# A change to a kernel

A Trainium2 kernel in raw Bass. Each change is traced through the code before it is run; then its result is given, and at the end why.

## The inputs

From the reference program:

~~~python
kernel_name = 'mk_conv_preact_d4_conv_nchw256_r4_dbd8c4'
~~~

The reference program's inputs, by name, type and shape:

~~~text
x: float32 [8, 64, 56, 56]
L0_conv_w1: float32 [12, 64]
L0_conv_b1: float32 [12]
L0_conv_w2: float32 [576, 12]
L0_conv_b2: float32 [576]
L0_conv_ws: float32 [9, 64]
L0_conv_bs: float32 [9]
L0_conv_fn_std: float32 [576]
L1_conv_Wq: float32 [8, 64]
L1_conv_bq: float32 [8]
L1_conv_Wk: float32 [8, 64]
L1_conv_bk: float32 [8]
L1_conv_Wv: float32 [64, 64]
L1_conv_bv: float32 [64]
L2_conv_weight: float32 [64, 64, 3, 3]
L2_conv_bias: float32 [64]
L3_conv_q_w: float32 [16, 64]
L3_conv_k_w: float32 [16, 64]
L3_conv_v_w: float32 [64, 64]
~~~

## The kernel

This version passes the check below. Parts that the changes do not touch are left out, as marked.

~~~python
from contextlib import ExitStack
import concourse.bass as bass
from concourse import mybir
F32 = mybir.dt.float32
F32R = mybir.dt.float32r
BF16 = mybir.dt.bfloat16
ALU = mybir.AluOpType
ACT = mybir.ActivationFunctionType
X = mybir.AxisListType.X
ds = bass.ds
B, C, H, W = 8, 64, 56, 56
P = 2 * C
GROUPS = B // 2
HW = H * W
ROWS = 8
CH = ROWS * W
NJ = HW // CH
PW = W + 2
PADDED = PW * (H + 2) + 4
TAPS = 9
MID = 12
CR = 8
DK = 16
GAIN_OVER_K = float(2.0 ** 0.5) / 3
THRESHOLD = 0.05
# ... lines 26 to 51 stand in the diff
FRONT_ROOT = 16
# ... lines 53 to 87 stand in the diff
def key_rows(j):
    return min(QC, HW - j * QC)
def pool_sums_upto(j):
    return sum(1 for i in range(max(j, 1) + 1) if i not in DVE_SUMS)
def dve_sums_upto(j):
# ... lines 93 to 100 stand in the diff
            return ctx.enter_context(nc.sbuf_tensor(name, shape, dt))
        def sem(name):
            return ctx.enter_context(nc.semaphore(name))
        xin = sb("xin", [P, HW])
        xw = sb("xw", [P, HW])
# ... lines 106 to 108 left out
        xnf = sb("xnf", [P, HW])
# ... lines 110 to 114 left out
        identb = sb("identb", [P, P], BF16)
        ones = sb("ones", [P, C])
# ... lines 117 to 135 left out
        sfs = sb("sfs", [SP2, 6, NSP * 2])
        wsm = sb("wsm", [P, 3])
        sfp = sb("sfp", [SP2, NSP, 3, PITCH], BF16)
# ... lines 139 to 153 stand in the diff
        accP = sb("accP", [QC, 2, CH])
# ... lines 155 to 163 stand in the diff
        PS = ctx.enter_context(nc.psum_tensor("PS", [P, 8, 512], F32))
        small = PS[:, 7, :]
        ACCB = 4
        OB = 6
        FB = 4
# ... lines 169 to 175 stand in the diff
            return t[:, ds(off, n * PW)].rearrange("p (r w) -> p r w", w=PW)[:, :, 0:W]
        def rows(ap):
            return ap.rearrange("p (r w) -> p r w", w=W)
        def wcol(name):
            return wz[:, COLS[name][0]:COLS[name][1]]
        def v(name, n=P):
            return vec[0:n, VEC[name][0]:VEC[name][1]]
        identf = cs[:, CST["ident"][0]:CST["ident"][1]]
# ... lines 184 to 192 left out
        cleared = sem("memory_cleared")
# ... lines 194 to 203 left out
        xn_ready = [sem(f"xn_ready_{i}") for i in range(4)]
# ... lines 205 to 229 left out
        xh_ready = sem("xh_ready")
        xl_ready = sem("xl_ready")
# ... lines 232 to 242 stand in the diff
        v_ready = sem("v_ready")
        mx_ready = sem("max_scores_ready")
        mx_free = sem("max_bank_free")
        mxstep = sem("max_split_step")
        negm = sem("negmax_parts_ready")
        mrow_ps = sem("max_rows_in_psum")
        mrow = sem("max_rows_ready")
        st_ready = sem("scores_ready")
        exp_done = sem("exp_done")
        pv_done = sem("pv_done")
        psum_pool = sem("exps_summed_by_pool")
        psum_dve = sem("exps_summed_by_dve")
        ocopy = sem("output_copied")
        d_ready = sem("denominators_ready")
        recip = sem("reciprocals_ready")
# ... lines 258 to 261 left out
        block = ctx.enter_context(nc.Block())
        @block.sync
        def _(sp):
            sp.dma_start(xin[:, :], x[0]).then_inc(x_loaded, 16)
            few, sel = COLS["conv"][0], CST["sel"][0]
            for dst, src in ((cs[:, 0:sel], cst[:, 0:sel]), (vec[:, :], vectors), (wz[:, 0:few], weights[:, 0:few])):
                sp.dma_start(dst, src).then_inc(w_loaded, 16)
# ... lines 269 to 307 stand in the diff
            nc.vector.memset(mhalf[:, :], -0.5)
            nc.vector.memset(phalf[:, :], 0.5)
            nc.vector.memset(ones[:, :], 1.0)
# ... lines 311 to 317 stand in the diff
                dve.wait_ge(w_loaded, 3 * 16)
                nc.vector.reduce_sum(wsm[:, 0:2], wsv, X)
                nc.vector.reduce_sum(wsm[:, 2:3], v("bs"), X).then_inc(consts, 1)
# ... lines 321 to 323 left out
                nc.vector.scalar_tensor_tensor(out=v("bs"), in0=wsm[:, 2:3].to_broadcast([P, TAPS]),
                                               scalar=-1.0 / TAPS, in1=v("bs"), op0=ALU.mult,
                                               op1=ALU.add).then_inc(consts, 1)
# ... lines 327 to 421 left out
            def group(g, more):
# ... lines 423 to 479 left out
                for j in range(NJ):
                    dve.wait_ge(xn_ready[2], NJ * g + j + 1)
                    nc.vector.tensor_tensor(pad_rows(xl, ROWS * j + 1, ROWS, 1), pad_rows(xnp, ROWS * j + 1, ROWS, 1),
                                            pad_rows(xh, ROWS * j + 1, ROWS, 1).bitcast(F32),
                                            ALU.subtract).then_inc(xl_ready, 1)
                for j in range(NJ):
                    c = slice(j * CH, (j + 1) * CH)
                    dve.wait_ge(conv_ready, NJ * g + j + 1)
                    nc.vector.scalar_tensor_tensor(out=xw[:, c], in0=PS[:, j, 0:CH], scalar=v("bc"), in1=xw[:, c],
                                                   op0=ALU.add, op1=ALU.add).then_inc(l2_done, 1)
                    if j:
                        dve.wait_ge(l2_done, NJ * g + j)
# ... lines 492 to 523 stand in the diff
                        dve.wait_ge(fin_done, sidx + 1)
                    ins = nc.vector.reciprocal(Rr[:, i * QUART:(i + 1) * QUART], PS[:, 7, i * QUART:(i + 1) * QUART])
                    if i == 3:
                        ins.then_inc(recip, 1)
                def front_at(j):
                    if j == 0:
                        front_stats(g + 1)
                    elif j == 3:
                        squares(g + 1, 0, front)
                    elif j == 4:
                        var_eps(g + 1, 0, front)
                    elif j == 6:
                        front_bias(g + 1)
                    elif j == 8:
                        front_mid(g + 1)
                    elif j == 15:
                        front_sum_squares(g + 1)
                    elif j == 18:
                        front_parts(g + 1)
                    elif j == 19:
# ... lines 544 to 570 stand in the diff
                            else:
# ... lines 572 to 589 stand in the diff
            centre_weights()
            squares(0, 0, front)
            var_eps(0, 0, front)
# ... lines 593 to 602 left out
        @block.scalar
        def _(act):
# ... lines 605 to 611 stand in the diff
            def padded(t, j):
                return pad_rows(t, ROWS * j + 1, ROWS, 1)
            def load_table(func):
                nc.scalar.activation(junk[:, 0:1], ones[:, 0:1], func)
            def front_normalise(g, j):
                if j == 0:
                    act.wait_ge(gn_nb[0], g + 1)
                normalise_chunk(padded(xnp, j), xin, j, xn_ready[0])
            def front_root(g):
                act.wait_ge(sfvar_ready, g + 1)
                nc.scalar.activation(sfs[:, 4, :], sfs[:, 2, :], ACT.Sqrt, scale=1.0 / (TAPS - 1)).then_inc(sfsd_ready, 1)
            def front_spatial_filter(g, j):
                act.wait_ge(sft_ready, NJ * g + j + 1)
                nc.scalar.activation(rows(SF[:, j * CH:(j + 1) * CH]), pad_rows(sTb[0:3 * PITCH, j % 2, :], 0, ROWS),
                                     ACT.Copy).then_inc(SF_ready, 1)
            def group(g, more):
# ... lines 628 to 632 left out
                for j in range(NJ):
# ... lines 634 to 638 left out
                    nc.scalar.activation(att[:, j % 2, :], PS[:, 3 + j % 3, 0:CH], ACT.Sigmoid,
                                         bias=uc[:, 1:2]).then_inc(att_ready, 1)
                act.wait_ge(gn_nb[2], g + 1)
                for dst, j, done in ([(xh, 0, xh_ready), (xh, 1, xh_ready), (xnp, 0, xn_ready[2]), (xnp, 1, xn_ready[2])]
                                     + [(dst, j, done) for j in range(2, NJ)
# ... lines 644 to 721 stand in the diff
            for j in range(NJ):
                front_spatial_filter(0, j)
            with act.Fori(0, GROUPS - 1) as g:
                group(g, True)
            group(GROUPS - 1, False)
        @block.gpsimd
        def _(pool):
            pool.sem_inc(psum_pool, POOL_SUMS)
# ... lines 730 to 741 stand in the diff
            def channel_root(g):
                pool.wait_ge(yvar_ready, g + 1)
                nc.gpsimd.tensor_tensor(ys[:, 4:5], ys[:, 3:4], phalf[:, :], ALU.pow).then_inc(ysd_ready, 1)
            def group(g, more):
                with pool.Fori(0, NJ) as j:
# ... lines 747 to 749 left out
                    nc.gpsimd.tensor_tensor(pu[:, 0, :], prod[:, 1, :], prod[:, 3, :], ALU.add).then_inc(pool_step, 1)
                    pool.wait_ge(pool_step, POOL_STEPS * (k + 1) + 1)
                    nc.gpsimd.tensor_tensor(pu[:, 1, :], pu[:, 0, :], xin[:, ds(j * CH, CH)], ALU.add).then_inc(pool_step, 1)
# ... lines 753 to 758 left out
                    nc.gpsimd.tensor_tensor(pu[:, 2, :], pu[:, 0, :], prod[:, 7, :], ALU.add).then_inc(pooltaps, 1)
                power(g, 1)
                for j in range(NJ):
                    c = slice(j * CH, (j + 1) * CH)
                    pool.wait_ge(gated_ready, NJ * g + j + 1)
                    nc.gpsimd.tensor_tensor(xw[:, c], xw[:, c], gated[:, j % 2, :], ALU.add).then_inc(l1_done, 1)
                power(g, 2)
                power(g, 3)
                def finish(sidx, s):
                    pool.wait_ge(ocopy, sidx + 2)
                    pool.wait_ge(recip, sidx + 2)
                    nc.gpsimd.tensor_tensor(fin[:, :], Osb[:, :], Rr[:, :], ALU.mult).then_inc(fin_step, 1)
# ... lines 771 to 786 stand in the diff
                                pool.wait_ge(d_ready, sidx + 1)
# ... lines 788 to 800 stand in the diff
            with pool.Fori(0, GROUPS - 1) as g:
                group(g, True)
            group(GROUPS - 1, False)
        @block.tensor
        def _(pe):
            mm = nc.tensor.matmul
            pe.sem_inc(tap_added, PE_TAPS)
            pe.sem_inc(l0_done, 2)
# ... lines 809 to 815 stand in the diff
            def pair_var(g, layer, bank):
                pe.wait_ge(gn_sq[layer], g + 1)
                mm(bank[:, 1:2], pair, sq[:, :], start=True, stop=True).then_inc(gn_pv[layer], 1)
            def front_mid(g):
                pe.wait_ge(pooled_ready, 2 * g + 1)
                mm(front[0:2 * MID, 2:3], wcol("w1"), pooled[:, 0:1], start=True, stop=True).then_inc(mid_ready, 1)
            def front_channel_filter(g):
                pe.wait_ge(y1_ready, g + 1)
                for t in range(TAPS):
                    last = mm(small[:, 8 + t:9 + t], wcol("w2")[0:2 * MID, t * P:(t + 1) * P], y1[:, :],
                              start=True, stop=True)
                last.then_inc(y_ready, 1)
            def front_spatial_filter(g, j):
                pe.wait_ge(xn_ready[0], NJ * g + j + 1)
                for i in range(4 * j, 4 * j + 4):
                    last = mm(PS[0:SP2, SFB, i * PART:(i + 1) * PART], xnp[:, (2 * i + 1) * PW + 1:(2 * i + 3) * PW + 1],
                              wcol("ws"), start=True, stop=True)
                if j == NJ - 1:
                    last.then_inc(sfT_ready, 1)
# ... lines 835 to 844 left out
            def group(g, more):
# ... lines 846 to 880 left out
                for j in range(NJ):
# ... lines 882 to 888 left out
                    mm(PS[:, 3 + j % 3, 0:CH], U[:, :], xnj, start=True, stop=True).then_inc(l1_ps, 1)
                pair_stats(2)
                def convolve(j, need):
                    for src, ready in ((xh, xh_ready), (xl, xl_ready)):
                        pe.wait_ge(ready, NJ * g + need)
                        for t in range(TAPS):
                            last = mm(PS[:, j, 0:CH], wt[:, t * P:(t + 1) * P],
                                      pad_rows_at(src, j * (ROWS * PW) + (t // 3) * PW + t % 3, ROWS),
                                      start=(src is xh and t == 0), stop=(src is xl and t == TAPS - 1))
                    last.then_inc(conv_ready, 1)
                with pe.Fori(0, NJ - 1) as j:
# ... lines 900 to 935 stand in the diff
                    for h in range(2):
                        mm(PS[C * h:C * h + C, 7, 0:CH], ones[:, :], accP[:, h, :], start=True, stop=False)
                        last = mm(PS[C * h:C * h + C, 7, 0:CH], ones[:, :], accD[:, h, :], start=False, stop=True)
                    last.then_inc(d_ready, 1)
                def front_at(j):
                    if j == 2:
                        pair_mean(g + 1, 0, front)
                    elif j == 3:
                        pair_var(g + 1, 0, front)
                    elif j == 7:
                        front_mid(g + 1)
                    elif j == 16:
                        pe.wait_ge(recip, NJ * g + NJ)
                        front_channel_filter(g + 1)
                    if FRONT_SF <= j < FRONT_SF + NJ:
                        front_spatial_filter(g + 1, j - FRONT_SF)
# ... lines 952 to 1016 stand in the diff
            front_mid(0)
            for j in range(NJ):
                front_spatial_filter(0, j)
# ... lines 1020 to 1033 left out
    for part in range(3):
# ... lines 1035 to 1039 left out
def kernel(**inputs):
# ... lines 1041 to 1046 left out
    def put(name, block, at, row):
        col = COLS[name][0] + at
        arrays["weights"][row:row + block.shape[0], col:col + block.shape[1]] = block
    def put_vector(name, row, block):
        arrays["vectors"][row:row + block.shape[0], VEC[name][0]:VEC[name][1]] = block
    w2 = a["L0_conv_w2"].reshape(C, TAPS, MID)
    wc = a["L2_conv_weight"].reshape(C, C, TAPS)
    for h in range(2):
        put("w1", a["L0_conv_w1"].T, MID * h, C * h)
        put("ws", a["L0_conv_ws"].T, TAPS * h, C * h)
# ... lines 1057 to 1064 stand in the diff
            put("conv", wc[:, :, t].T, t * P + C * h, C * h)
        put_vector("b2", C * h, a["L0_conv_b2"].reshape(C, TAPS))
        put_vector("fn", C * h, a["L0_conv_fn_std"].reshape(C, TAPS))
# ... lines 1068 to 1081 left out
~~~

## The check

Each version is built for the chip and then run in the instruction-level simulator with its race detector on. The run must end, and the outputs must be finite and agree with the reference within bounds. A version can fail by a data race, a semaphore race, a deadlock, NaN or inf, wrong values, a read of memory that it has not written, or a refusal by the build. The simulator fills memory that was never written with NaN and refuses most reads of bytes that still belong to an earlier tile.

## Change 1, to the kernel above

~~~diff
--- before.py
+++ after.py
@@ -26,26 +26,23 @@
 SP2 = 2 * PW
 NSP = H // 2
 PART = 2 * TAPS
-SPREADS = 12
 PITCH = 32
 QC = 128
 NQ = -(-HW // QC)
-KROWS = 6 * DK
-QUART = CH // 4
+KROWS = 50
+MROW = 32
 BLK = 128
 HWQ = -(-HW // BLK) * BLK
-EARLY_TILES = 2
+QUART = CH // 4
+STEPS = NQ * NJ
 FINISH_STEP = 3
-TILES = 2 * NJ
-PAIR_TILES = 7 * TILES
-GROUP_TILES = (NJ // 2) * PAIR_TILES
-FIRST_TILES = 4 * TILES
-PSLOTS = 5
+FIRST_PAIRS = 4 * NJ
+PAIRS = 21 * NJ
+PSLOTS = 7
 TAP_BANKS = 3
 PE_TAPS = TAPS // 2 + 1
 POOL_STEPS = 3
 DVE_SUMS = (3, 7, 11, 15, 19, 23, 24)
-TURN = 7
 FRONT_XN = 7
 FRONT_SF = 8
 FRONT_TR = (20, 20, 21, 22, 23, 24, 24)
@@ -53,35 +50,28 @@
 TO_ACCP = 5
 SPLIT_STEP = 19
 ROWS_STEP = 21
-FREE7 = range(8, SPLIT_STEP)
-DENSITY = [2] * 3 + [1.5] * 5 + [2.4] * 12 + [1.6, 0.3, 1.6, 2.2, 2.2]
-def plan_tiles():
-    plan, steps, held = [], [], {4: 0, 5: 0, 7: 0}
-    early = 3 * TILES
-    for span, tiles in ((range(0, SPLIT_STEP + 1), early),
-                        (range(SPLIT_STEP + 1, NQ + SPLIT_STEP + 1), PAIR_TILES - early)):
-        total = sum(DENSITY[i % NQ] for i in span)
-        done = 0
-        for i in span:
-            steps += [i] * (round(tiles * (done + DENSITY[i % NQ]) / total) - round(tiles * done / total))
-            done += DENSITY[i % NQ]
-    for i, step in enumerate(steps):
-        banks = (4, 5, 7) if step % NQ in FREE7 else (4, 5)
-        bank = min(banks, key=lambda b: held[b])
-        plan.append((step, bank, held[bank]))
-        held[bank] = i + 1
+def plan_pairs():
+    plan, at = [], 0
+    for block, end in ((3, 20), (4, 45), (3, 70), (4, 95), (3, 120), (4, 145)):
+        weight = [0.5 if 3 <= k % NQ < 7 else 1.0 for k in range(at, end)]
+        done = 0.0
+        for k, w in zip(range(at, end), weight):
+            n = round(block * NJ * (done + w) / sum(weight)) - round(block * NJ * done / sum(weight))
+            plan += [k] * n
+            done += w
+        at = end
     return plan
-PLAN = plan_tiles()
+PLAN = plan_pairs()
 COLS = {}
 _at = 0
-for _name, _n in (("w1", 2 * MID), ("ws", PART), ("wv", P), ("wk", 2 * CR), ("qk3", 4 * DK), ("wv3", P),
+for _name, _n in (("w1", 2 * MID), ("ws", PART), ("wv", P), ("wk", 2 * CR), ("wq3", P), ("wk3", P), ("wv3", P),
                   ("w2", TAPS * P), ("wq", P), ("conv", TAPS * P)):
     COLS[_name] = (_at, _at + _n)
     _at += _n
 WCOLS = _at
 VEC = {"b2": (0, 9), "fn": (9, 18), "b1": (18, 19), "bk": (19, 20), "bq": (20, 21), "bv": (21, 22),
-       "bc": (22, 23), "bs": (23, 32)}
-VCOLS = 32
+       "bc": (22, 23), "bs": (23, 32), "qlow": (32, 33), "klow": (33, 34), "kone": (34, 35)}
+VCOLS = 36
 CST = {"ident": (0, P), "pair": (P, 2 * P), "half": (2 * P, 3 * P), "half8": (3 * P, 4 * P),
        "sel": (4 * P, (4 + TAPS) * P)}
 CCOLS = (4 + TAPS) * P
@@ -93,8 +83,8 @@
     return sum(1 for i in range(j + 1) if i in DVE_SUMS)
 POOL_SUMS = pool_sums_upto(NQ - 1)
 NDVE = len(DVE_SUMS)
-def tiles_at(step):
-    return [i for i, (at, _, _) in enumerate(PLAN) if at == step]
+def pairs_at(k):
+    return [i for i, at in enumerate(PLAN) if at == k]
 def build(nc, x, weights, vectors, cst, out):
     with ExitStack() as ctx:
         def sb(name, shape, dt=F32):
@@ -139,15 +129,13 @@
         km = sb("km", [2 * CR, 2])
         uc = sb("uc", [P, 2])
         U = sb("U", [P, P])
-        parts = sb("parts", [4 * DK, 3, HW], BF16)
-        Qa = sb("Qa", [P, 2, HWQ], BF16)
-        Ka = sb("Ka", [P, 2, HW], BF16)
+        Qa = sb("Qa", [P, HWQ], F32R)
+        Ka = sb("Ka", [P, HWQ], F32R)
         VT = sb("VT", [QC, NQ, P])
         Pb = sb("Pb", [QC, PSLOTS, 2, CH])
         flat = Pb[:, :, :, :].rearrange("p a b c -> p (a b c)")
         tneg = flat[:, 0:TAPS * P]
         prod = flat[:, 0:TAPS * CH].rearrange("p (t n) -> p t n", t=TAPS)
-        rest = flat[0:4 * DK, 0:HW].rearrange("p (a n) -> p a n", a=NJ)
         flat = VT[:, :, :].rearrange("p a b -> p (a b)")
         pu = flat[:, 0:3 * CH].rearrange("p (a n) -> p a n", a=3)
         SF = xnf[0:3 * PITCH, 0:HW // 2].bitcast(BF16)
@@ -155,9 +143,10 @@
         accQ = sb("accQ", [QC, 2, CH])
         accD = sb("accD", [QC, 2, CH])
         att, gated = accP, accD
-        nmt = sb("nmt", [BLK, PAIR_TILES // NJ, NJ])
-        nm = sb("nm", [BLK, 2, 8])
-        mp = sb("mp", [BLK, 8, 3], BF16)
+        high = (accP, accQ)
+        nmt = sb("nmt", [BLK, 7, NJ, 2])
+        nm = sb("nm", [BLK, 4, 2])
+        mp = sb("mp", [BLK, 4, P])
         Osb = sb("Osb", [P, CH])
         Rr = sb("Rr", [P, CH])
         fin = sb("fin", [P, CH])
@@ -169,7 +158,6 @@
         SFB = 5
         front = PS[:, FB, :]
         sTb = PS[:, FB:SFB + 1, :].bitcast(BF16)
-        rowb = PS[:, 7, :].bitcast(BF16)
         def pad_rows(t, r0, n, c0=0):
             return t[:, r0 * PW + c0:(r0 + n) * PW + c0].rearrange("p (r w) -> p r w", w=PW)[:, :, 0:W]
         def pad_rows_at(t, off, n):
@@ -232,11 +220,8 @@
         conv_ready = sem("conv_ready")
         l2_done = sem("l2_chunk_done")
         qk_ps = sem("qk_in_psum")
-        part_h = sem("qk_part_high")
-        rest_h = sem("qk_rest")
-        part_m = sem("qk_part_middle")
-        part_l = sem("qk_part_low")
-        qk_loaded = [sem(f"qk_rows_loaded_{h}") for h in range(2)]
+        high_ready = sem("qk_high_ready")
+        qk_built = sem("qk_rows_built")
         first_ready = sem("first_max_scores_ready")
         first_used = sem("first_max_scores_reduced")
         v_ps = sem("v_in_psum")
@@ -269,39 +254,21 @@
             for dst, src in ((cs[:, sel:], cst[:, sel:]), (wz[:, few:], weights[:, few:])):
                 sp.dma_start(dst, src).then_inc(taps_loaded, 16)
             sp.sem_inc(stored, 16)
-            for loaded in qk_loaded:
-                sp.sem_inc(loaded, 16)
             for first in (ocopy, d_ready, recip, fin_done):
                 sp.sem_inc(first, 1)
-            def spread(part, h):
-                for dst, base, order in ((Qa, 2 * DK * h, (0, 0, 1, 0, 2, 1)),
-                                         (Ka, 2 * DK * h + DK, (0, 1, 0, 2, 0, 1))):
-                    for r in range(KROWS // DK):
-                        if order[r] == part:
-                            sp.dma_start(dst[DK * r:DK * r + DK, h, 0:HW],
-                                         parts[base:base + DK, part, :]).then_inc(qk_loaded[h], 16)
             def store(g):
                 with sp.Fori(0, NJ) as s:
                     sp.wait_ge(fin_done, NJ * g + s + 2)
                     sp.dma_start(out[g][:, ds(s * CH, CH)], xw[:, ds(s * CH, CH)]).then_inc(stored, 16)
             def group(g, last):
-                for h in range(2):
-                    for part, ready in enumerate((part_h, part_m, part_l)):
-                        if h == 0:
-                            sp.wait_ge(ready, NJ * g + NJ)
-                        spread(part, h)
                 if not last:
+                    sp.wait_ge(qk_built, NJ * g + NJ)
                     sp.dma_start(xin[:, :], x[g + 1]).then_inc(x_loaded, 16)
                 store(g)
             with sp.Fori(0, GROUPS - 1) as g:
                 group(g, False)
             group(GROUPS - 1, True)
             sp.wait_ge(stored, 16 * (NJ * GROUPS + 1))
-        def low_part(dve, g, j):
-            c = slice(j * CH, (j + 1) * CH)
-            dve.wait_ge(part_m, NJ * g + j + 1)
-            nc.vector.tensor_tensor(parts[:, 2, c], rest[:, j, :], parts[:, 1, c],
-                                    ALU.subtract).then_inc(part_l, 1)
         @block.vector
         def _(dve):
             nc.vector.memset(xnp[:, :], 0.0).then_inc(borders, 1)
@@ -311,7 +278,7 @@
             nc.vector.memset(sfp[:, :, :, :], 0.0).then_inc(setup, 1)
             dve.sem_inc(prod_ready, TAP_BANKS)
             dve.sem_inc(mx_free, 1)
-            dve.sem_inc(first_used, NJ)
+            dve.sem_inc(first_used, 2)
             dve.sem_inc(psum_dve, NDVE)
             def centre_weights():
                 wsv = wcol("ws").rearrange("p (h t) -> p h t", h=2)
@@ -492,32 +459,32 @@
                         chunk_stats(xw, j - 1)
                 dve.wait_ge(l2_done, NJ * g + NJ)
                 stats(g, 3, chunk_stats(xw, NJ - 1))
-                for j in range(NJ):
+                def build_rows(j):
                     c = slice(j * CH, (j + 1) * CH)
-                    dve.wait_ge(part_h, NJ * g + j + 1)
-                    nc.vector.tensor_tensor(rest[:, j, :], PS[0:4 * DK, j, 0:CH], parts[:, 0, c],
-                                            ALU.subtract).then_inc(rest_h, 1)
-                for j in range(NJ):
-                    low_part(dve, g, j)
-                def max_tile(i, base, bank):
-                    dve.wait_ge(mx_ready, base + i + 1)
-                    nc.vector.reduce_max(nmt[:, i // NJ, i % NJ:i % NJ + 1], PS[0:BLK, bank, 0:CH], X,
+                    b = 4 + 2 * (j % 2)
+                    dve.wait_ge(high_ready, NJ * g + j + 1)
+                    for half, (dst, low) in enumerate(((Qa, "qlow"), (Ka, "klow"))):
+                        ins = nc.vector.scalar_tensor_tensor(out=dst[:, c], in0=high[j % 2][:, half, :], scalar=v(low),
+                                                             in1=PS[:, b + half, 0:CH], op0=ALU.mult, op1=ALU.add)
+                    ins.then_inc(qk_built, 1)
+                def max_pair(i):
+                    dve.wait_ge(mx_ready, PAIRS * g + i + 1)
+                    nc.vector.reduce_max(nmt[:, i // NJ % 7, i % NJ, :], PS[0:BLK, 4:6, 0:CH], X,
                                          negate=True).then_inc(mx_free, 1)
-                def first_tile(i):
-                    h, blk, t = i // (FIRST_TILES // 2), i // NJ % 4, i % NJ
-                    dve.wait_ge(first_ready, FIRST_TILES * g + i + 1)
-                    nc.vector.reduce_max(nmt[:, 2 * blk + h, t:t + 1], PS[0:BLK, t, 0:CH], X,
+                def first_pair(t, blk):
+                    i = 4 * t + blk
+                    dve.wait_ge(first_ready, FIRST_PAIRS * g + i + 1)
+                    nc.vector.reduce_max(nmt[:, blk, t, :], PS[0:BLK, 2 * (i % 2):2 * (i % 2) + 2, 0:CH], X,
                                          negate=True).then_inc(first_used, 1)
                 def split_max(sidx, a, n):
                     def step(ins, k):
                         ins.then_inc(mxstep, 1)
-                        dve.wait_ge(mxstep, 4 * sidx + k)
-                    m, less = nm[:, 0, 0:n], nm[:, 1, 0:n]
-                    step(nc.vector.tensor_reduce(m, nmt[:, a:a + n, :], X, ALU.min), 1)
-                    step(nc.vector.tensor_copy(mp[:, 0:n, 0], m), 2)
-                    step(nc.vector.tensor_tensor(less, m, mp[:, 0:n, 0], ALU.subtract), 3)
-                    step(nc.vector.tensor_copy(mp[:, 0:n, 1], less), 4)
-                    nc.vector.tensor_tensor(mp[:, 0:n, 2], less, mp[:, 0:n, 1], ALU.subtract).then_inc(negm, 1)
+                        dve.wait_ge(mxstep, 2 * sidx + k)
+                    m = nm[:, 0:n, :]
+                    top, rest = mp[:, 0:n, MROW::C], mp[:, 0:n, MROW + 1::C]
+                    step(nc.vector.tensor_reduce(m, nmt[:, a:a + n, :, :].rearrange("p b t h -> p b h t"), X, ALU.min), 1)
+                    step(nc.vector.tensor_copy(top.bitcast(F32R), m), 2)
+                    nc.vector.tensor_tensor(rest.bitcast(F32R), m, top, ALU.subtract).then_inc(negm, 1)
                 def reciprocals(sidx, i):
                     if i == 0:
                         dve.wait_ge(d_ready, sidx + 2)
@@ -544,27 +511,27 @@
                         front_centre(g + 1)
                     elif j == 22:
                         front_channel_filter(g + 1)
-                def superblock(sidx, half, base, first):
-                    if half == 2:
+                def superblock(s):
+                    sidx = NJ * g + s
+                    if s == NJ - 1:
                         assert n[0] == LINKS, n[0]
                     for j in range(NQ):
-                        if half == 2 and more:
+                        if s == NJ - 1 and more:
                             front_at(j)
-                        if half < 2:
-                            for i in tiles_at(NQ * half + j):
-                                max_tile(i, base, PLAN[i][1])
-                            if j == SPLIT_STEP:
-                                dve.wait_ge(mx_free, base + (3 * TILES if half == 0 else PAIR_TILES) + 1)
-                                if half == 0:
-                                    split_max(sidx + 1, 0, 6)
-                                else:
-                                    split_max(sidx + 1, 6, 8)
-                        if FINISH_STEP <= j < FINISH_STEP + 4 and not first:
+                        for i in pairs_at(NQ * s + j):
+                            max_pair(i)
+                        if j == SPLIT_STEP and s < NJ - 1:
+                            dve.wait_ge(mx_free, PAIRS * g + 7 * NJ * (s // 2) + (7 * NJ if s % 2 else 3 * NJ) + 1)
+                            if s % 2 == 0:
+                                split_max(sidx + 1, 0, 3)
+                            else:
+                                split_max(sidx + 1, 3, 4)
+                        if FINISH_STEP <= j < FINISH_STEP + 4 and s:
                             reciprocals(sidx - 1, j - FINISH_STEP)
                         if j in DVE_SUMS:
                             r = key_rows(j)
-                            dve.wait_ge(exp_done, NQ * sidx + j + 1)
-                            e = Pb[0:r, j % PSLOTS, :, :]
+                            dve.wait_ge(exp_done, STEPS * g + NQ * s + j + 1)
+                            e = Pb[0:r, (NQ * s + j) % PSLOTS, :, :]
                             if j == DVE_SUMS[0]:
                                 dve.wait_ge(d_ready, sidx + 1)
                                 nc.vector.tensor_copy(accD[0:r, :, :], e).then_inc(psum_dve, 1)
@@ -572,18 +539,17 @@
                                 dve.wait_ge(psum_dve, NDVE * (sidx + 1) + dve_sums_upto(j) - 1)
                                 nc.vector.tensor_tensor(accD[0:r, :, :], accD[0:r, :, :], e,
                                                         ALU.add).then_inc(psum_dve, 1)
-                for i in range(FIRST_TILES):
-                    first_tile(i)
-                dve.wait_ge(first_used, FIRST_TILES * (g + 1) + NJ)
-                split_max(NJ * g, 0, 8)
-                def pair_of(t, first):
-                    base = GROUP_TILES * g + PAIR_TILES * t
-                    superblock(NJ * g + 2 * t, 0, base, first)
-                    superblock(NJ * g + 2 * t + 1, 1, base, False)
-                pair_of(0, True)
-                with dve.Fori(1, NJ // 2) as t:
-                    pair_of(t, False)
-                superblock(NJ * g + NJ - 1, 2, 0, False)
+                for j in range(3):
+                    build_rows(j)
+                for t in range(NJ):
+                    for blk in range(4):
+                        first_pair(t, blk)
+                    if t + 3 < NJ:
+                        build_rows(t + 3)
+                dve.wait_ge(first_used, FIRST_PAIRS * (g + 1) + 2)
+                split_max(NJ * g, 0, 4)
+                for s in range(NJ):
+                    superblock(s)
                 for i in range(4):
                     reciprocals(NJ * g + NJ - 1, i)
             front_stats(0)
@@ -605,7 +571,7 @@
             act.sem_inc(pv_done, PSLOTS)
             act.wait_ge(borders, 1)
             act.wait_ge(setup, 1)
-            act.wait_ge(cleared, 5)
+            act.wait_ge(cleared, 6)
             def normalise_chunk(dst, src, j, done):
                 nc.scalar.activation(dst, rows(src[:, j * CH:(j + 1) * CH]), ACT.Identity,
                                      bias=nb[:, :], scale=rstd[:, :]).then_inc(done, 1)
@@ -644,78 +610,72 @@
                                         for dst, done in ((xh, xh_ready), (xnp, xn_ready[2]))]):
                     normalise_chunk(padded(dst, j), xw, j, done)
                 act.wait_ge(gn_nb[3], g + 1)
+                def normalise_tokens(j):
+                    normalise_chunk(rows(xnf[:, j * CH:(j + 1) * CH]), xw, j, xn_ready[3])
+                normalise_tokens(0)
+                normalise_tokens(1)
                 for j in range(NJ):
-                    normalise_chunk(rows(xnf[:, j * CH:(j + 1) * CH]), xw, j, xn_ready[3])
-                def middle_part(j):
-                    act.wait_ge(rest_h, NJ * g + j + 1)
-                    nc.scalar.activation(parts[:, 1, j * CH:(j + 1) * CH], rest[:, j, :],
-                                         ACT.Copy).then_inc(part_m, 1)
-                for j in range(NJ):
+                    if j + 2 < NJ:
+                        normalise_tokens(j + 2)
                     act.wait_ge(qk_ps, NJ * g + j + 1)
-                    if j == 0:
-                        for loaded in qk_loaded:
-                            act.wait_ge(loaded, 16 * (SPREADS * g + 1))
-                    nc.scalar.activation(parts[:, 0, j * CH:(j + 1) * CH], PS[0:4 * DK, j, 0:CH],
-                                         ACT.Copy).then_inc(part_h, 1)
-                for j in range(NJ):
-                    middle_part(j)
+                    if j >= 2:
+                        act.wait_ge(qk_built, NJ * g + j - 1)
+                    nc.scalar.activation(high[j % 2][:, :, :].bitcast(F32R), PS[:, 4 + 2 * (j % 2):6 + 2 * (j % 2), 0:CH],
+                                         ACT.Identity, bias=v("kone")).then_inc(high_ready, 1)
                 for i in range(NJ):
                     m = min(4, NQ - 4 * i)
                     r = key_rows(NQ - 1) if m < 4 else QC
                     act.wait_ge(v_ps, NJ * g + i + 1)
                     nc.scalar.activation(VT[0:r, 4 * i:4 * i + m, :],
-                                         PS[0:r, i, 0:m * P].rearrange("p (a b) -> p a b", b=P),
+                                         PS[0:r, 4 + (i + 2) % 4, 0:m * P].rearrange("p (a b) -> p a b", b=P),
                                          ACT.Copy).then_inc(v_ready, 1)
                 def max_rows(sidx, col, n):
                     act.wait_ge(mrow_ps, sidx + 1)
-                    nc.scalar.activation(Qa[KROWS:KROWS + 3, :, ds(col, n * BLK)],
-                                         rowb[KROWS:KROWS + 3, :].rearrange("p (h n) -> p h n", h=2)[:, :, 0:n * BLK],
-                                         ACT.Copy).then_inc(mrow, 1)
-                def exps(sidx, steps, odd, rows_of=None, front_of=None):
-                    for j in steps:
-                        r = key_rows(j)
-                        act.wait_ge(st_ready, NQ * sidx + j + 1)
-                        act.wait_ge(pv_done, NQ * sidx + j + 1)
-                        i = (j - PSLOTS) % NQ
-                        if i in DVE_SUMS:
-                            act.wait_ge(psum_dve, NDVE * (sidx + (j >= PSLOTS)) + dve_sums_upto(i))
-                        else:
-                            act.wait_ge(psum_pool, POOL_SUMS * (sidx + (j >= PSLOTS)) + pool_sums_upto(i))
-                        b = 2 * ((j + odd) % 2)
-                        nc.scalar.activation(Pb[0:r, j % PSLOTS, :, :], PS[0:r, b:b + 2, 0:CH],
-                                             ACT.Exp).then_inc(exp_done, 1)
-                        if j == ROWS_STEP + 2 and rows_of:
-                            max_rows(sidx + 1, *rows_of)
-                        if front_of is not None:
-                            if FRONT_XN <= j < FRONT_XN + NJ:
-                                front_normalise(front_of, j - FRONT_XN)
-                            for i in range(NJ):
-                                if FRONT_TR[i] == j - 1:
-                                    front_spatial_filter(front_of, i)
-                            if j == FRONT_ROOT:
-                                front_root(front_of)
-                def copy_output(sidx):
-                    act.wait_ge(pv_done, NQ * (sidx + 1) + PSLOTS)
+                    for h in range(2):
+                        r = C * h + MROW
+                        ins = nc.scalar.activation(Qa[r:r + 2, col:col + n * BLK], PS[r:r + 2, 7, 0:n * BLK], ACT.Copy)
+                    ins.then_inc(mrow, 1)
+                def exps(s, j):
+                    sidx, k = NJ * g + s, NQ * s + j
+                    r = key_rows(j)
+                    act.wait_ge(st_ready, STEPS * g + k + 1)
+                    act.wait_ge(pv_done, STEPS * g + k + 1)
+                    back, i = divmod(k - PSLOTS, NQ)
+                    if i in DVE_SUMS:
+                        act.wait_ge(psum_dve, NDVE * (NJ * g + back + 1) + dve_sums_upto(i))
+                    else:
+                        act.wait_ge(psum_pool, POOL_SUMS * (NJ * g + back + 1) + pool_sums_upto(i))
+                    b = 2 * (k % 2)
+                    nc.scalar.activation(Pb[0:r, k % PSLOTS, :, :], PS[0:r, b:b + 2, 0:CH], ACT.Exp).then_inc(exp_done, 1)
+                def front_at(j):
+                    if FRONT_XN <= j < FRONT_XN + NJ:
+                        front_normalise(g + 1, j - FRONT_XN)
+                    for i in range(NJ):
+                        if FRONT_TR[i] == j - 1:
+                            front_spatial_filter(g + 1, i)
+                    if j == FRONT_ROOT:
+                        front_root(g + 1)
+                def copy_output(sidx, k):
+                    act.wait_ge(pv_done, STEPS * g + k + PSLOTS)
                     act.wait_ge(fin_done, sidx + 1)
                     nc.scalar.activation(Osb[:, :], PS[:, OB, 0:CH], ACT.Copy).then_inc(ocopy, 1)
                 load_table(ACT.Exp)
                 max_rows(NJ * g, 0, 4)
-                exps(NJ * g, range(0, TURN), 0)
-                with act.Fori(0, NJ // 2) as t:
-                    n = NJ * g + 2 * t
-                    exps(n, range(TURN, NQ), 0, (2 * CH * t + 4 * BLK, 3))
-                    exps(n + 1, range(0, 1), 1)
-                    copy_output(n)
-                    exps(n + 1, range(1, NQ), 1, (2 * CH * t + 2 * CH, 4))
-                    exps(n + 2, range(0, 1), 0)
-                    copy_output(n + 1)
-                    exps(n + 2, range(1, TURN), 0)
-                exps(NJ * g + NJ - 1, range(TURN, NQ), 0, None, g + 1 if more else None)
+                for s in range(NJ):
+                    for j in range(NQ):
+                        exps(s, j)
+                        if j == 0 and s:
+                            copy_output(NJ * g + s - 1, NQ * s)
+                        if j == ROWS_STEP + 2 and s < NJ - 1:
+                            at = (4 + 7 * (s // 2) + (3 if s % 2 else 0)) * BLK
+                            max_rows(NJ * g + s + 1, at, 4 if s % 2 else 3)
+                        if s == NJ - 1 and more:
+                            front_at(j)
                 if more:
                     for j in range(NJ):
                         if FRONT_TR[j] == NQ - 1:
                             front_spatial_filter(g + 1, j)
-                copy_output(NJ * g + NJ - 1)
+                copy_output(NJ * g + NJ - 1, STEPS)
             for j in range(NJ):
                 front_normalise(0, j)
             front_root(0)
@@ -730,12 +690,11 @@
             pool.sem_inc(pooltaps, 1)
             pool.sem_inc(pool_step, POOL_STEPS)
             for i, (t, value) in enumerate(((xh[:, :].bitcast(F32), 0.0), (xl[:, :].bitcast(F32), 0.0),
-                                            (Qa[:, :, HW:HWQ], 0.0), (VT[key_rows(NQ - 1):QC, NQ - 1, :], 0.0),
-                                            (Ka[KROWS:KROWS + 3, :, :], 1.0))):
+                                            (Qa[:, HW:HWQ].bitcast(F32), 0.0), (Ka[:, HW:HWQ].bitcast(F32), 0.0),
+                                            (VT[key_rows(NQ - 1):QC, NQ - 1, :], 0.0), (mp[:, :, :], 0.0))):
                 nc.gpsimd.memset(t, value).then_inc(cleared, 1)
                 pool.wait_ge(cleared, i + 1)
             pool.wait_ge(setup, 1)
-            STEPS = 2 * NJ
             def power(g, layer):
                 pool.wait_ge(gn_ve[layer], g + 1)
                 nc.gpsimd.tensor_tensor(rstd[:, :], ve[:, :], mhalf[:, :], ALU.pow).then_inc(gn_rstd[layer], 1)
@@ -771,16 +730,18 @@
                     pool.wait_ge(fin_step, sidx + 1)
                     nc.gpsimd.tensor_tensor(xw[:, ds(s * CH, CH)], xw[:, ds(s * CH, CH)], fin[:, :],
                                             ALU.add).then_inc(fin_done, 1)
-                def superblock(sidx, s, first, front=False):
+                def superblock(s):
+                    sidx = NJ * g + s
                     for j in range(1, NQ):
-                        if front and j == 5:
+                        k = NQ * s + j
+                        if s == NJ - 1 and more and j == 5:
                             power(g + 1, 0)
-                        if front and j == 21:
+                        if s == NJ - 1 and more and j == 21:
                             channel_root(g + 1)
                         if j not in DVE_SUMS:
-                            pool.wait_ge(exp_done, NQ * sidx + j + 1)
+                            pool.wait_ge(exp_done, STEPS * g + k + 1)
                             if j == 1:
-                                nc.gpsimd.tensor_tensor(accQ[:, :, :], Pb[:, 0, :, :], Pb[:, 1, :, :],
+                                nc.gpsimd.tensor_tensor(accQ[:, :, :], Pb[:, (k - 1) % PSLOTS, :, :], Pb[:, k % PSLOTS, :, :],
                                                         ALU.add).then_inc(psum_pool, 2)
                                 continue
                             if j == TO_ACCP:
@@ -788,13 +749,11 @@
                             pool.wait_ge(psum_pool, POOL_SUMS * (sidx + 1) + pool_sums_upto(j) - 1)
                             nc.gpsimd.tensor_tensor((accQ if j < TO_ACCP else accP)[:, :, :],
                                                     (accQ if j <= TO_ACCP else accP)[:, :, :],
-                                                    Pb[:, j % PSLOTS, :, :], ALU.add).then_inc(psum_pool, 1)
-                        if j == FINISH_STEP + 5 and not first:
+                                                    Pb[:, k % PSLOTS, :, :], ALU.add).then_inc(psum_pool, 1)
+                        if j == FINISH_STEP + 5 and s:
                             finish(sidx - 1, s - 1)
-                superblock(NJ * g, 0, True)
-                with pool.Fori(1, NJ - 1) as s:
-                    superblock(NJ * g + s, s, False)
-                superblock(NJ * g + NJ - 1, NJ - 1, False, more)
+                for s in range(NJ):
+                    superblock(s)
                 finish(NJ * g + NJ - 1, NJ - 1)
             power(0, 0)
             channel_root(0)
@@ -809,7 +768,7 @@
             pe.wait_ge(w_loaded, 3 * 16)
             pe.wait_ge(consts, 2)
             pe.wait_ge(setup, 1)
-            pe.wait_ge(cleared, 5)
+            pe.wait_ge(cleared, 6)
             def pair_mean(g, layer, bank):
                 pe.wait_ge(gn_mean[layer], g + 1)
                 mm(bank[:, 0:1], pair, mv[:, 0:1], start=True, stop=True).then_inc(gn_pm[layer], 1)
@@ -900,36 +859,52 @@
                     convolve(j, j + 2)
                 convolve(NJ - 1, NJ)
                 pair_stats(3)
-                for j in range(NJ):
+                def project_qk(j):
+                    b = 4 + 2 * (j % 2)
                     pe.wait_ge(xn_ready[3], NJ * g + j + 1)
-                    mm(PS[0:4 * DK, j, 0:CH], wcol("qk3"), xnf[:, j * CH:(j + 1) * CH],
+                    if j >= 2:
+                        pe.wait_ge(qk_built, NJ * g + j - 1)
+                    mm(PS[:, b, 0:CH], wcol("wq3"), xnf[:, j * CH:(j + 1) * CH], start=True, stop=True)
+                    mm(PS[:, b + 1, 0:CH], wcol("wk3"), xnf[:, j * CH:(j + 1) * CH],
                        start=True, stop=True).then_inc(qk_ps, 1)
-                for j in range(NQ):
-                    r = key_rows(j)
-                    if j % 4 == 0:
-                        pe.wait_ge(rest_h, NJ * g + j // 4 + 1)
-                    last = mm(PS[0:r, j // 4, (j % 4) * P:(j % 4 + 1) * P], xnf[:, j * QC:j * QC + r], wcol("wv3"),
-                              start=True, stop=True)
-                    if j % 4 == 3 or j == NQ - 1:
-                        last.then_inc(v_ps, 1)
-                def max_tile(i, base, bank, left, col):
-                    blk, h, t = i // TILES, i // NJ % 2, i % NJ
-                    pe.wait_ge(mx_free, base + left + 1)
-                    mm(PS[0:BLK, bank, 0:CH], Qa[0:KROWS, h, ds(col + blk * BLK, BLK)],
-                       Ka[0:KROWS, h, t * CH:(t + 1) * CH], start=True, stop=True).then_inc(mx_ready, 1)
+                def project_v(i):
+                    if i < 4:
+                        pe.wait_ge(qk_built, NJ * (g + 1) - (1 if i < 2 else 0))
+                    else:
+                        pe.wait_ge(v_ready, NJ * g + i - 3)
+                    for j in range(4 * i, min(4 * i + 4, NQ)):
+                        r = key_rows(j)
+                        last = mm(PS[0:r, 4 + (i + 2) % 4, (j % 4) * P:(j % 4 + 1) * P], xnf[:, j * QC:j * QC + r],
+                                  wcol("wv3"), start=True, stop=True)
+                    last.then_inc(v_ps, 1)
+                def score_pair(b, blk, t):
+                    for h in range(2):
+                        r = C * h
+                        last = mm(PS[0:BLK, b + h, 0:CH], Qa[r:r + KROWS, blk * BLK:(blk + 1) * BLK],
+                                  Ka[r:r + KROWS, t * CH:(t + 1) * CH], start=True, stop=True)
+                    return last
+                def first_pair(t, blk):
+                    i = 4 * t + blk
+                    if blk == 0:
+                        pe.wait_ge(qk_built, NJ * g + max(t, 1) + 1)
+                    pe.wait_ge(first_used, FIRST_PAIRS * g + i + 1)
+                    score_pair(2 * (i % 2), blk, t).then_inc(first_ready, 1)
+                def max_pair(i):
+                    pe.wait_ge(mx_free, PAIRS * g + i + 1)
+                    score_pair(4, 4 + i // NJ, i % NJ).then_inc(mx_ready, 1)
                 def max_rows(sidx, n):
                     pe.wait_ge(negm, sidx + 1)
-                    for i in range(2 * n):
-                        at = (i % 2) * 4 * BLK + (i // 2) * BLK
-                        last = nc.tensor.transpose(rowb[KROWS:KROWS + 3, at:at + BLK], mp[:, i, :], identb[:, :])
+                    pe.wait_ge(recip, sidx)
+                    for i in range(n):
+                        last = nc.tensor.transpose(PS[:, 7, i * BLK:(i + 1) * BLK], mp[:, i, :], identf)
                     last.then_inc(mrow_ps, 1)
-                def scores(k, s, h):
-                    j = k % NQ
-                    r = key_rows(j)
-                    ins = mm(PS[0:r, 2 * (k % 2) + h, 0:CH], Ka[0:KROWS + 3, h, j * QC:j * QC + r],
-                             Qa[0:KROWS + 3, h, ds(s * CH, CH)], start=True, stop=True)
-                    if h == 1:
-                        ins.then_inc(st_ready, 1)
+                def scores(k):
+                    s, j = divmod(k, NQ)
+                    for h in range(2):
+                        r = C * h
+                        last = mm(PS[:, 2 * (k % 2) + h, 0:CH], Ka[r:r + KROWS, j * QC:(j + 1) * QC],
+                                  Qa[r:r + KROWS, s * CH:(s + 1) * CH], start=True, stop=True)
+                    last.then_inc(st_ready, 1)
                 def denominators(sidx):
                     pe.wait_ge(psum_pool, POOL_SUMS * (sidx + 2))
                     pe.wait_ge(psum_dve, NDVE * (sidx + 2))
@@ -952,65 +927,47 @@
                     for i in range(NJ):
                         if FRONT_TR[i] == j:
                             front_transpose(g + 1, i)
-                def superblock(s, half, base, col, first):
+                def superblock(s):
                     sidx = NJ * g + s
-                    seen7 = False
                     for j in range(NQ):
-                        k = NQ * (half % 2) + j
-                        tiles = [] if half == 2 else [i for i in tiles_at(k) if not first or i >= EARLY_TILES]
-                        def next_tile(seen7):
-                            if tiles:
-                                i = tiles.pop(0)
-                                if PLAN[i][1] == 7 and not seen7:
-                                    pe.wait_ge(recip, sidx + 1)
-                                    seen7 = True
-                                max_tile(i, base, PLAN[i][1], PLAN[i][2], col)
-                            return seen7
-                        pe.wait_ge(exp_done, NQ * sidx + j + 1)
+                        k = NQ * s + j
+                        pe.wait_ge(exp_done, STEPS * g + k + 1)
                         if j == 0:
                             pe.wait_ge(ocopy, sidx + 1)
                         for h in range(2):
                             last = mm(PS[C * h:C * h + C, OB, 0:CH], VT[:, j, C * h:C * h + C],
-                                      Pb[:, j % PSLOTS, h, :], start=(j == 0), stop=(j == NQ - 1))
+                                      Pb[:, k % PSLOTS, h, :], start=(j == 0), stop=(j == NQ - 1))
                         last.then_inc(pv_done, 1)
-                        for h in range(2):
-                            if j < NQ - 2 or half < 2:
-                                if j == NQ - 2 and h == 0:
-                                    pe.wait_ge(mrow, sidx + 2)
-                                scores(k + 2, s + (j >= NQ - 2), h)
-                            seen7 = next_tile(seen7)
-                        while tiles:
-                            seen7 = next_tile(seen7)
-                        if j == FINISH_STEP - 1 and not first:
+                        if k + 2 < STEPS:
+                            if j == NQ - 2:
+                                pe.wait_ge(mrow, sidx + 2)
+                            scores(k + 2)
+                        for i in pairs_at(k):
+                            max_pair(i)
+                        if j == FINISH_STEP - 1 and s:
                             denominators(sidx - 1)
-                        if half == 2 and more:
+                        if s == NJ - 1 and more:
                             front_at(j)
-                        if j == ROWS_STEP and half < 2:
-                            max_rows(sidx + 1, 3 + half)
-                def pair_of(t, first):
-                    base = GROUP_TILES * g + PAIR_TILES * t
-                    col = 2 * CH * t + 4 * BLK
-                    superblock(2 * t, 0, base, col, first)
-                    superblock(2 * t + 1, 1, base, col, False)
+                        if j == ROWS_STEP and s < NJ - 1:
+                            max_rows(sidx + 1, 4 if s % 2 else 3)
+                for j in range(3):
+                    project_qk(j)
+                for t in range(NJ):
+                    for blk in range(4):
+                        first_pair(t, blk)
+                    if t + 3 < NJ:
+                        project_qk(t + 3)
+                    else:
+                        for i in range(2 * (t - 4), min(2 * (t - 3), NJ)) if t >= 4 else ():
+                            project_v(i)
+                project_v(NJ - 1)
                 pe.wait_ge(v_ready, NJ * (g + 1))
-                for i in range(FIRST_TILES):
-                    h, blk, t = i // (FIRST_TILES // 2), i // NJ % 4, i % NJ
-                    if i % (FIRST_TILES // 2) == 0:
-                        pe.wait_ge(qk_loaded[h], 16 * (SPREADS * (g + 1) + 1))
-                    pe.wait_ge(first_used, FIRST_TILES * g + i + 1)
-                    mm(PS[0:BLK, t, 0:CH], Qa[0:KROWS, h, blk * BLK:(blk + 1) * BLK],
-                       Ka[0:KROWS, h, t * CH:(t + 1) * CH], start=True, stop=True).then_inc(first_ready, 1)
                 max_rows(NJ * g, 4)
-                for i in range(EARLY_TILES):
-                    max_tile(i, GROUP_TILES * g, PLAN[i][1], 0, 4 * BLK)
                 pe.wait_ge(mrow, NJ * g + 1)
-                for j in range(2):
-                    for h in range(2):
-                        scores(j, 0, h)
-                pair_of(0, True)
-                with pe.Fori(1, NJ // 2) as t:
-                    pair_of(t, False)
-                superblock(NJ - 1, 2, 0, 0, False)
+                for k in range(2):
+                    scores(k)
+                for s in range(NJ):
+                    superblock(s)
                 denominators(NJ * g + NJ - 1)
             pair_mean(0, 0, front)
             pair_var(0, 0, front)
@@ -1057,8 +1014,13 @@
         put("wv", a["L1_conv_Wv"].T, C * h, C * h)
         put("wk", a["L1_conv_Wk"].T, CR * h, C * h)
         put("wq", a["L1_conv_Wq"], C * h, CR * h)
-        put("qk3", a["L3_conv_q_w"].T, 2 * DK * h, C * h)
-        put("qk3", a["L3_conv_k_w"].T, 2 * DK * h + DK, C * h)
+        for name, w in (("wq3", a["L3_conv_q_w"].T), ("wk3", a["L3_conv_k_w"].T)):
+            for at in (0, DK, MROW + 2):
+                put(name, w, C * h + at, C * h)
+        put_vector("qlow", C * h + MROW + 2, np.full((DK, 1), -1.0))
+        put_vector("klow", C * h + DK, np.full((DK, 1), -1.0))
+        put_vector("klow", C * h + MROW, np.ones((2, 1)))
+        put_vector("kone", C * h + MROW, np.ones((2, 1)))
         put("wv3", a["L3_conv_v_w"].T, C * h, C * h)
         for t in range(TAPS):
             put("w2", w2[:, t].T, t * P + C * h, MID * h)
~~~

### Trace

1. The hunks, in order.
- Constants: `KROWS` 50, `MROW` 32, `STEPS` 175, `PSLOTS` 5 to 7. `plan_pairs` replaces the tile plan. New weight columns `wq3` and `wk3`, new vectors `qlow`, `klow`, `kone`.
- Buffers: `parts` and `rest` go. `Qa` and `Ka` become F32R [128, 3200]. `high` aliases `accP` and `accQ`. `nmt`, `nm` and `mp` are reshaped.
- Semaphores: `high_ready` and `qk_built` replace the part and load semaphores. `first_used` starts at 2.
- sync: the spread DMAs go, and the xin load waits on `qk_built`.
- DVE: `build_rows`, `max_pair`, `first_pair`, a two-step `split_max`, and unrolled superblocks.
- ACT: `high` written from banks 4-7, V copied from rotating banks, row copies from bank 7, exps unrolled.
- Pool: six memsets, local `STEPS` removed, slot k % 7.
- PE: two-row-half scores, projections interleaved with the first pairs.
- Host: packing of the new columns.

2. Space and aliases. `Pb` grows by 2·896·4 = 7168 bytes, `mp` by about 2000, `wz` by 768, `Ka` by 256. `parts` frees 18816. The total falls. `prod` needs 9·448 = 4032 elements of 6272, so it fits.

3. Is the score algebra right? Per half, `wq3` and `wk3` fill columns 0, 16 and 34, so PSUM rows 32-33 and 50-63 are 0. `bias=v("kone")` makes `high` 1 on rows 32-33 for both halves of the pair. For `Qa`, `qlow` is -1 on rows 34-49, leaving q, q, 0, q_low. For `Ka`, `klow` is -1 on 16-31 and +1 on 32-33, leaving k, k_low, 1, k. The product is qk + qk_low + (row 32 + row 33) + q_low·k. During the max pass the rows of `Qa` are 0, as `build_rows` writes 0·1+0 there. The bias leaking into Q is harmless because `qlow` is 0 on those rows.

4. Projection banks. j=0 uses 4,5; j=1 uses 6,7; j=2 uses 4,5 after `qk_built` NJ*g+1, so build 0 has read them. ACT's `high[0]` for j=2 waits for the same value. j=6 uses 4,5 after 5, which is builds 0-4. Before j=0, conv banks 4-6 were read by DVE before the layer-3 statistics that `xn_ready[3]` follows. `qk_built` is only on the second DVE write; ScalarE and VectorE queues are strict FIFO by the Trainium skill's PSUM page, and the passing `reciprocals` also signals only on its fourth instruction. That precedent alone is not decisive, but the two writes go to different buffers and the later instruction does not start until the pipe empties, as the VectorE page's DRAIN section says.

5. Could the interleave deadlock? PE issues qk 0-2, pairs t=0, qk 3, pairs t=1, and so on. DVE issues builds 0-2, pairs t=0, build 3. qk 3 waits for 2 builds; build 3 waits on ACT `high` 3, which needs qk 3 and build 1. t=3 needs 4 builds, and build 3 comes after t=0 on DVE. t=6 needs 7, and build 6 comes after t=3, with qk 6 after t=3 on PE. Every wait points backwards. Block 3 ends at column 512, inside chunk 1, which `max(t, 1) + 1` covers.

6. First-pair banks. With `first_used` at 2, pair i starts once pairs 0 to i-2 are reduced; banks alternate 0,1 and 2,3. Per group 28 are added, matching `FIRST_PAIRS * g`. In each pair K=50 starts at partitions 0 and 64, in two different banks. The TensorE hazard of two row tiles in one bank does not arise.

7. V banks. i=0,1 go to 6,7 after six builds (j=5 was the last user). i=2,3 go to 4,5 after seven. i=4 goes to 6 after `v_ready` 1, i=5 to 7 after 2, i=6 to 4 after 3. ACT reads the same `4 + (i + 2) % 4`. PE then waits for all seven before `max_rows` takes bank 7 and pairs take 4,5.

8. Plan against splits. Blocks end at k = 20, 45, 70, 95, 120, 145; DVE splits at j=19, that is k = 19, 44, 69, 94, 119, 144, after `pairs_at(k)`. The weights are halves, so each span ends exactly and the total is 147 = `PAIRS`. For s=0 the wait is 21+1, for s=1 49+1, for s=5 147+1, with the initial 1. `nmt` slots 0-2 and 3-6 match `split_max(…, 0, 3)` and `(…, 3, 4)`. `mxstep` gains 2 per split, one split per sidx.

9. Max rows. `mp` columns 32, 96 get the rounded value and 33, 97 the remainder. The transpose puts these on partitions 32, 33, 96, 97 of bank 7. The other columns are zero by the sixth memset, and PE waits for `cleared` 6 before anything DVE needs from it to write `mp`. Destination columns for s=0..5 are 512-896, 896-1408, 1408-1792, 1792-2304, 2304-2688, 2688-3200. Superblock s=3 reads 1344-1792 while 1792 onward is written, so there is no overlap, and s=5 reads 2240-2688.

10. Is bank 7 free? `max_rows(S)` waits `recip` ≥ S. With S = sidx+1 and an initial 1, reciprocals(sidx-1) reaches sidx+1. The denominators at j=2 follow the `mrow` wait at j=23 of the previous superblock. At a group start the wait is one too weak by itself, but `negm` follows the previous reciprocals on DVE.

11. `Pb` reuse. Exp k needs `pv_done` k+1 with 7 preset, so PV k-7 is done. divmod(k-7, 25) at k=0 gives back=-1, i=18: pool count 18·NJ·g + upto(18), satisfied by the preset in group 0. At k=7, back=0, i=0 waits 2 pool sums, matching the +2 at j=1. 175 is divisible by 7, so slots line up across groups. PV at j=24 reads rows 64-127 of its slot; k=24 is slot 3, filled by k=3, 10 and 17, and the `VT` rows there are zeroed.

12. Pads. `Qa` and `Ka` columns 3136-3200 are zeroed, so scores with 128 columns at j=24 and block 24 of `Qa` read written bytes. The F32R buffers are zeroed through a `bitcast(F32)`, as `xh` is.

13. Steady loop. Step k of PE needs exp k; exp k needs sums k-7; DVE sum at j=3 needs `d_ready` sidx+1, given by PE at j=2. The mx pair needs the one before reduced. `copy_output` waits PV through 25s-1, issued before PE's `ocopy` wait. At j=23 PE waits `mrow`, which ACT gives right after exp 23. No cycle appears. Front work in s=6 takes banks 4,5 at k≥152, after the last pair at k=144, ordered through DVE.

14. Left out: the guards on `tneg` and `prod`. They carry no verdict.

15. Weighing. No fault was found in banks, counts, aliases or algebra. The riskiest new access is ACT writing `high[j % 2]` over its earlier contents, closed by `act.wait_ge(qk_built, NJ * g + j - 1)`. The forecast is a pass, with residual doubt on unseen lines and the F32R precision.

Verdict before the run: it passes the check (chance of passing: 80 in 100).

### Result

The version passed the check.

## Why change 1 passed

A near version failed with a data race:

~~~text
PsumBankConflict: PSUM bank conflict (core 0): PE WRITE(PS) and the earlier Activation READ(PS) both use PSUM bank 7, partitions 0-31, and nothing orders them: the earlier instruction is Activation instruction #64 and engine PE is only synchronized with Activation instructions through #61.
Prior Instruction I-3265 : ACT Activation wait:S[v_in_psum]>=R[Activation_tmp_3202] out=[dt.float32@VT_set+2560:[[3200, 128], [1, 512]]] in=[dt.float32@PS_set+3584:[[4096, 128], [1, 512]], 0, 1, 0] func=ActivationFunctionType.Copy  update:S[v_ready]++1
[cut]
~~~

From that version to this one:

~~~diff
--- before.py
+++ after.py
@@ -962,6 +962,6 @@
                             project_v(i)
                 project_v(NJ - 1)
+                pe.wait_ge(v_ready, NJ * (g + 1))
                 max_rows(NJ * g, 4)
-                pe.wait_ge(v_ready, NJ * (g + 1))
                 pe.wait_ge(mrow, NJ * g + 1)
                 for k in range(2):
~~~

The easiest place to break is PSUM bank 7 between V projection and the first maximum rows. `project_v(i)` uses bank `4 + (i + 2) % 4`, so i=1 and i=5 land in bank 7, which ACT copies into `VT`. `max_rows(NJ * g, 4)` then transposes into that same bank. What keeps this right is `pe.wait_ge(v_ready, NJ * (g + 1))` standing before `max_rows`.

The near version has that wait after it. The message's ACT read is at PS offset 3584 = 7·512, bank 7, and VT offset 2560 = 20·128, tile 20, hence i=5. PE's latest ACT knowledge is then `project_v(6)`'s wait for `v_ready` NJ*g+3, met by copy i=2. That is instruction #61, and copy i=5 is three later, #64, exactly as reported. The PE writer is not named, but the transposes of `max_rows` are the only PE writes of bank 7 between `project_v(5)` and the moved wait. Its waits do not help: `negm` follows DVE work on first pairs, which needs no V copy, and `recip` concerns earlier denominators.

The rule is in the PSUM page: engines must be kept apart by bank × quadrant. The page says the chip raises `PSUM_COLLISION` and does not stall. Of the other bank changes, several close through `qk_built`, `first_used`, `mx_free` and, for the reuse of the V banks and the first maximum pair in banks 4 and 5, `v_ready`.

The trace in hindsight. The forecast was right. Step 7 decided it: it put i=5 in bank 7 and closed the bank with the wait for all seven copies before `max_rows`. The near run confirms that wait is needed.

Step 4 is false in "the later instruction does not start until the pipe empties": the DRAIN section adds that a next op that is not held starts earlier, and that the drain is no data-visibility fence. The simulator pass does not settle this for the chip.

Step 15 picked the `high` overwrite as riskiest; its quoted guard is real, but the near run broke elsewhere. Recounted, the plan's 147 pairs, the row columns, the slots and the space figures agree with the code. The pass settles the doubts on F32R precision and unseen lines for this check; step 14 only listed left-out lines and gave no verdict on them.

To carry over. When a change rotates PSUM banks through a projection and then hands one to another PE write, find the last engine read of that bank and check that a PE wait that covers that read stands before the write, not merely before a later use.
